# A change to a kernel

A Trainium2 kernel in raw Bass. Each change is traced through the code before it is run; then its result is given, and at the end why.

## The inputs

From the reference program:

~~~python
kernel_name = 'mk_adj_resnorm_d4_adj_r2_6e0825'
~~~

The reference program's inputs, by name, type and shape:

~~~text
x: float32 [8, 1024, 64]
adj: float32 [1024, 1024]
L0_gnn_H: float32 [1024, 64]
L0_gnn_W: float32 [64, 64]
L0_gnn_W_ind: float32 [64, 64]
L0_gnn_a_node: float32 [64]
L0_gnn_a_gn: float32 [64]
L0_gnn_a_ge: float32 [64]
L0_gnn_fcW: float32 [64, 128]
L0_gnn_fcb: float32 [128]
L0_gnn_av: float32 [128]
L1_gnn_Wh: float32 [8, 64, 128]
L1_gnn_bh: float32 [8, 128]
L1_gnn_W_out: float32 [1024, 64]
L1_gnn_b_out: float32 [64]
L2_gnn_intervention_value: float32 [1, 64]
L2_gnn_W1: float32 [64, 128]
L2_gnn_b1: float32 [64]
L2_gnn_W2: float32 [64, 64]
L2_gnn_b2: float32 [64]
L3_gnn_W: float32 [64, 64]
L3_gnn_a: float32 [128]
~~~

## The kernel

This version passes the check below. Parts that the changes do not touch are left out, as marked.

~~~python
from contextlib import ExitStack
import numpy as np
import concourse.bass as bass
from concourse import mybir
F32 = mybir.dt.float32
F16 = mybir.dt.float16
BF16 = mybir.dt.bfloat16
I32 = mybir.dt.int32
ACT = mybir.ActivationFunctionType
ALU = mybir.AluOpType
AX = mybir.AxisListType
P = 128
B, N, D = 8, 1024, 64
NT = N // P
HEADS, HID = 8, 128
E = 64
HALF = 512
NEG = -1.0e30
LOWEST = -3.0e38
SPLIT = 4096.0
LN_PEAK = 10.397207708
EPS = 1e-5
FREE = 1
# ... lines 24 to 26 left out
    def sb(self, name, shape, dt=F32):
        return self.ctx.enter_context(self.nc.sbuf_tensor(self.tag + name, shape, dt))
# ... lines 29 to 38 left out
def cols(i, width=P):
    return slice(i * width, (i + 1) * width)
def apart(eng, c):
    eng.sem_inc(c["passed"], 1)
# ... lines 43 to 106 left out
def l0_prepare(nc, w, X, st):
    with ExitStack() as ctx:
# ... lines 109 to 140 left out
        S = {k: m.sem("l0_" + k) for k in (
            "projected", "slope", "lrelu", "h_copied", "masked", "nmax", "alpha_exp", "alpha_inv", "alpha", "alphaT_ps",
            "alphaT", "agg_ps", "agg", "agg_exp", "agg_relu", "he", "edge_ps", "q", "Tse", "beta_t", "beta32",
            "beta_hi", "beta", "se_ps", "c_lg", "c_max", "c_sub", "c_exp", "c_sum", "c_inv", "c_inv2", "c_ready",
            "cT_ps", "cT_hi", "batch")}
        with nc.Block() as block:
# ... lines 147 to 185 left out
                    dve.tensor_tensor(out=lg[:, :], in0=psN[:, :], in1=lg[:, :], op=ALU.max).then_inc(S["lrelu"], 1)
# ... lines 187 to 275 left out
            def _(pe):
                pe.sem_inc(S["projected"], FREE)
                ident = st["ident"]
# ... lines 279 to 344 left out
                    dve.tensor_scalar(out=st["neg"][:, t, :], in0=adj[:, t % 2, :], scalar1=0.0, scalar2=NEG,
                                      op0=ALU.is_equal, op1=ALU.mult).then_inc(deg_part, 1)
# ... lines 347 to 395 left out
        S = {k: m.sem("edge_" + k) for k in ("beta", "coef", "v", "exp", "relu", "elu", "y", "summed", "g")}
# ... lines 397 to 512 left out
        S = {k: m.sem("comb_" + k) for k in ("staged", "tr", "indT", "fc", "tanh", "diff", "w", "w1", "gN", "d", "d2", "d3", "x")}
# ... lines 514 to 518 left out
                    pool.tensor_copy(indb[:, :, :], IND[:, :, b, :]).then_inc(S["staged"], 1)
                    pool.tensor_copy(gb[:, :], gT[:, b, :]).then_inc(S["staged"], 1)
# ... lines 521 to 593 left out
BIAS, SCALE_P, SCALE_N, WOUT = HID, HID + 1, HID + 2, HID + 3
def l1_prepare(nc, w, c, X, st):
    with ExitStack() as ctx:
# ... lines 597 to 604 left out
        S = {k: m.sem("l1p_" + k) for k in ("x_hi", "x_lo", "m_ps", "m_abs", "m_max", "pow2", "inv", "scale", "ms",
                                            "m_hi", "m_lo", "mask", "xt_ps", "xt_act", "xt_dve")}
        XP, M12, tab = st["XP"], st["M12"], st["tab"]
        with nc.Block() as block:
# ... lines 609 to 616 left out
            def _(dve):
# ... lines 618 to 622 left out
                dve.scalar_tensor_tensor(out=xp[:, :, D:2 * D], in0=x, scalar=SPLIT, in1=xp[:, :, 0:D],
                                         op0=ALU.mult, op1=ALU.subtract).then_inc(S["x_lo"], 1)
                dve.wait_ge(S["m_abs"], 1)
                dve.tensor_reduce(out=top[:, 0, :], in_=Ms[:, :, :], axis=AX.X, op=ALU.max).then_inc(S["m_abs"], 1)
# ... lines 627 to 633 left out
                dve.reciprocal(top[:, 3, :], top[:, 2, :]).then_inc(S["inv"], 1)
                dve.wait_ge(loaded, 16 * 6)
                dve.tensor_copy(tab[:, :, BIAS], bh[:, :]).then_inc(S["scale"], 1)
                dve.tensor_scalar(out=tab[:, :, SCALE_P], in0=top[:, 2, :], scalar1=2.0 ** -20, scalar2=None,
                                  op0=ALU.mult).then_inc(S["scale"], 1)
                dve.tensor_scalar(out=tab[:, :, SCALE_N], in0=top[:, 2, :], scalar1=-(2.0 ** -20), scalar2=None,
                                  op0=ALU.mult).then_inc(S["scale"], 1)
# ... lines 641 to 657 left out
            def _(pool):
                pool.memset(st["H2"][:, :, :, :], 0.0).then_inc(S["mask"], 1)
# ... lines 660 to 678 left out
            def _(act):
                act.wait_ge(S["m_ps"], 1)
                act.activation(Ms[:, :, :], psM[:, :, :], ACT.Abs).then_inc(S["m_abs"], 1)
                for b in range(B):
                    act.wait_ge(S["xt_ps"], b + 1)
                    act.activation(st["XT1"][D:P, b, :], psX[b % 2][0:D, :], ACT.Copy).then_inc(S["xt_act"], 1)
                    act.activation(st["XT1"][0:D, b, :], psX[b % 2][0:D, :], ACT.Copy).then_inc(S["xt_act"], 1)
def l1_heads(nc, c, st):
    U = B * HEADS
    with ExitStack() as ctx:
        m = Mem(nc, ctx)
        XT1, XT2, XP, M12, H2, tab, ident = (st[k] for k in ("XT1", "XT2", "XP", "M12", "H2", "tab", "ident"))
        neg = c["neg"]
        TQ = [m.sb(f"TQ{q}", [P, TAB]) for q in range(2)]
        GT = [m.sb(f"GT{q}", [P, N], F16) for q in range(2)]
        gg = m.sb("gg", [P, NT, P], F16)
        Z = m.sb("Z1", [P, 4, N])
        mx = m.sb("mx1", [P, 4])
        nb = m.sb("nb1", [P, 4])
        rs = [m.sb(f"rs{q}", [P, NT]) for q in range(2)]
        rinv = m.sb("rinv", [P, 4])
# ... lines 700 to 705 left out
        psS = [m.ps(f"psS{i}", [P, N]) for i in range(2)]
        psE = [m.ps(f"psE{i}", [P, HALF]) for i in range(2)]
# ... lines 708 to 710 left out
        S = {k: m.sem("l1_" + k) for k in (
            "table", "g_ps", "g_hi", "g_lo", "gt_ps", "gt", "scores", "masked", "bias", "exps", "transposed", "hi", "lo",
            "o_ps", "rinv", "r_ps", "r_copied", "o_scaled", "y_ps", "y_biased", "y", "h2_ps", "h2")}
        def bh(u):
            return (u // HEADS, u % HEADS)
        with nc.Block() as block:
            @block.gpsimd
            def _(pool):
                def stage(u, q):
                    pool.tensor_copy(TQ[q][:, :], tab[:, u % HEADS, :]).then_inc(S["table"], 1)
                def unit(u, q, first=False, last=False):
                    if not first:
                        pool.wait_ge(S["h2_ps"], 2 * u)
                    if not last:
                        stage(u + 1, 1 - q)
# ... lines 726 to 731 left out
            def _(pe):
# ... lines 733 to 743 left out
                def scores(u, q, t):
                    b, _ = bh(u)
                    for xt, first in ((XT1, True), (XT2, False)):
                        for hf in range(2):
                            last = pe.matmul(psS[t % 2][:, cols(hf, HALF)], GT[q][:, cols(t)], xt[:, b, cols(hf, HALF)],
                                             start=first, stop=not first)
                    last.then_inc(S["scores"], 1)
                def transpose(u, t, first=False):
                    g = NT * u + t
                    pe.wait_ge(S["exps"], g + 1)
                    for k in range(2):
                        if not (first and t == 0):
                            pe.wait_ge(S["lo"], 2 * g - 1 + k)
                        for j in range(4):
                            last = pe.transpose(psE[k][:, cols(j)], Z[:, t % 4, cols(4 * k + j)], ident[:, :])
                        last.then_inc(S["transposed"], 1)
                def attend(u, half, j0):
                    b, _ = bh(u)
                    for j in range(j0, j0 + 4):
                        pe.matmul(psA[:, :], XP[:, j, b, :], EH[half][:, j, :], start=(j == 0), stop=False)
                        last = pe.matmul(psA[:, :], XP[:, j, b, :], EL[half][:, j, :], start=False, stop=(j == NT - 1))
                    if j0:
                        last.then_inc(S["o_ps"], 1)
                def spread_sums(i):
                    pe.wait_ge(S["rinv"], i + 1)
                    for t in range(4):
                        last = pe.matmul(psB[:, cols(t)], rinv[:, t:t + 1].broadcast_to([P, P]), ident[:, :],
# ... lines 771 to 776 left out
                    pe.wait_ge(S["y"], i + 1)
                    for t in range(4):
                        last = pe.matmul(psB[:, cols(t, D)], yr[:, cols(t)], TQ[q][:, WOUT:WOUT + D],
                                         start=True, stop=True)
                    last.then_inc(S["h2_ps"], 1)
                def unit(u, q, first=False, last=False):
                    for t in range(NT):
                        if t < NT - 2:
                            pe.wait_ge(S["masked"], NT * u + t + 1)
                            scores(u, q, t + 2)
                        elif not last:
                            if t == NT - 2:
                                pe.wait_ge(S["gt"], u + 2)
                            pe.wait_ge(S["masked"], NT * u + t + 1)
# ... lines 791 to 799 stand in the diff
                                pe.wait_ge(S["h2"], 2 * u - 1)
                            if not last:
                                g_product(u + 1)
                        if t == 2 and not first:
                            if not last:
                                pe.wait_ge(S["g_lo"], u + 2)
                            else:
                                pe.wait_ge(S["h2"], 2 * u - 1)
                            spread_sums(2 * u - 1)
                        if t == 3:
                            if not first:
                                times_w(2 * u - 1, 1 - q)
                                pe.wait_ge(S["r_copied"], 2 * u)
                            if not last:
                                g_transpose(u + 1)
                        if t == 4 and not first:
                            if not last:
                                pe.wait_ge(S["gt"], u + 2)
                            times_wout(2 * u - 1, 1 - q)
                        if t == 5:
                            if not first:
                                pe.wait_ge(S["y_biased"], 2 * u)
                            pe.wait_ge(S["lo"], 16 * u + 8)
                            attend(u, 0, 0)
                        if t == 6:
                            attend(u, 0, 4)
                            if not first:
                                pe.wait_ge(S["h2"], 2 * u)
                            else:
                                pe.wait_ge(S["gt"], u + 2)
# ... lines 830 to 836 stand in the diff
                scores(0, 0, 0)
                scores(0, 0, 1)
                unit(0, 0, first=True)
                with pe.Fori(0, U // 2 - 1) as i:
                    unit(2 * i + 1, 1)
                    unit(2 * i + 2, 0)
                unit(U - 1, 1, last=True)
                times_wout(2 * U - 2, 1)
                pe.wait_ge(S["lo"], 16 * U)
                attend(U - 1, 1, 0)
                attend(U - 1, 1, 4)
                pe.wait_ge(S["h2"], 2 * U - 1)
                spread_sums(2 * U - 1)
# ... lines 850 to 852 left out
            def _(act):
                def exps(u, q, t):
                    act.wait_ge(S["bias"], NT * u + t + 1)
                    act.activation(Z[:, t % 4, :], Z[:, t % 4, :], ACT.Exp, bias=nb[:, t % 4:t % 4 + 1],
                                   scale=TQ[q][:, SCALE_P:SCALE_P + 1], accum_out=rs[q][:, t:t + 1])\
                        .then_inc(S["exps"], 1)
                def high(u, t, first=False):
                    g = NT * u + t
                    half = t // 4
                    if t % 4 == 0 and not first:
                        act.wait_ge(S["o_ps"], 2 * u + half - 1)
                    for k in range(2):
                        act.wait_ge(S["transposed"], 2 * g + k + 1)
                        act.activation(EH[half][:, 4 * k:4 * k + 4, cols(t % 4)],
                                       psE[k][:, :].rearrange("p (j n) -> p j n", n=P), ACT.Copy).then_inc(S["hi"], 1)
                def g_high(u):
                    act.wait_ge(S["g_ps"], u + 1)
                    act.activation(gg[:, :, 0:D], psB[:, :].rearrange("p (t f) -> p t f", f=D), ACT.Copy,
                                   scale=1.0 / SPLIT).then_inc(S["g_hi"], 1)
                def g_copy(u, q):
                    act.wait_ge(S["gt_ps"], u + 1)
                    act.activation(GT[q][:, :], psB16, ACT.Copy).then_inc(S["gt"], 1)
                def copy_sums(i):
                    act.wait_ge(S["r_ps"], i + 1)
                    act.activation(Rs[:, :], psB[:, :], ACT.Copy, scale=1.0 / SPLIT).then_inc(S["r_copied"], 1)
                def add_bias(i, q):
                    act.wait_ge(S["y_ps"], i + 1)
                    act.activation(yb[:, :], psA[:, :], ACT.Identity, bias=TQ[q][:, BIAS:BIAS + 1])\
                        .then_inc(S["y_biased"], 1)
                def unit(u, q, first=False, last=False):
                    for t in range(NT):
                        if t < NT - 1:
                            exps(u, q, t + 1)
                        elif not last:
                            exps(u + 1, 1 - q, 0)
                        high(u, t, first)
                        if t == 1 and not last:
                            g_high(u + 1)
                        if t == 2 and not first:
                            copy_sums(2 * u - 1)
                        if t == 3:
                            if not first:
                                add_bias(2 * u - 1, 1 - q)
                            if not last:
                                g_copy(u + 1, 1 - q)
                        if t == 6:
                            copy_sums(2 * u)
                        if t == 7:
                            add_bias(2 * u, q)
# ... lines 902 to 912 left out
            def _(dve):
                def mask(u, q, t):
                    g = NT * u + t
                    dve.wait_ge(S["scores"], g + 1)
                    apart(dve, c)
                    dve.tensor_tensor_reduce(out=Z[:, t % 4, :], in0=psS[t % 2][:, :], in1=neg[:, t, :], scale=1.0,
                                             scalar=LOWEST, op0=ALU.add, op1=ALU.max,
                                             accum_out=mx[:, t % 4:t % 4 + 1]).then_inc(S["masked"], 1)
                    if t == 0:
                        dve.wait_ge(S["table"], u + 1)
                    dve.wait_ge(S["masked"], g + 1)
                    dve.tensor_scalar(out=nb[:, t % 4:t % 4 + 1], in0=mx[:, t % 4:t % 4 + 1],
                                      scalar1=TQ[q][:, SCALE_N:SCALE_N + 1], scalar2=LN_PEAK,
                                      op0=ALU.mult, op1=ALU.add).then_inc(S["bias"], 1)
                def low(u, t):
                    g = NT * u + t
                    half = t // 4
                    for k in range(2):
                        dve.wait_ge(S["hi"], 2 * g + k + 1)
                        dve.tensor_tensor(out=EL[half][:, 4 * k:4 * k + 4, cols(t % 4)],
                                          in0=psE[k][:, :].rearrange("p (j n) -> p j n", n=P),
                                          in1=EH[half][:, 4 * k:4 * k + 4, cols(t % 4)],
                                          op=ALU.subtract).then_inc(S["lo"], 1)
# ... lines 936 to 940 left out
                def invert(i, q, half):
                    dve.wait_ge(S["exps"], 4 * i + 4)
                    dve.reciprocal(rinv[:, :], rs[q][:, 4 * half:4 * half + 4]).then_inc(S["rinv"], 1)
                def scale(i):
                    dve.wait_ge(S["r_copied"], i + 1)
                    dve.wait_ge(S["o_ps"], i + 1)
                    dve.tensor_tensor(out=OT[:, :], in0=psA[:, :], in1=Rs[:, :], op=ALU.mult).then_inc(S["o_scaled"], 1)
                def lrelu(i):
                    dve.wait_ge(S["y_biased"], i + 1)
                    dve.scalar_tensor_tensor(out=yr[:, :], in0=yb[:, :], scalar=0.01, in1=yb[:, :],
                                             op0=ALU.mult, op1=ALU.max).then_inc(S["y"], 1)
                def add_h2(i, u, half):
                    b = u // HEADS
                    dst = H2[:, 4 * half:4 * half + 4, b, :]
                    dve.wait_ge(S["h2_ps"], i + 1)
                    dve.tensor_tensor(out=dst, in0=dst, in1=psB[:, 0:4 * D].rearrange("p (t f) -> p t f", f=D),
                                      op=ALU.add).then_inc(S["h2"], 1)
                def unit(u, q, first=False, last=False):
                    for t in range(NT):
                        if t < NT - 2:
                            mask(u, q, t + 2)
                        elif not last:
                            mask(u + 1, 1 - q, t - NT + 2)
                        low(u, t)
                        if t == 0 and not first:
                            add_h2(2 * u - 2, u - 1, 0)
                            invert(2 * u - 1, 1 - q, 1)
                        if t == 1 and not last:
                            g_low(u + 1)
                        if t == 2 and not first:
                            scale(2 * u - 1)
                        if t == 3 and not first:
                            lrelu(2 * u - 1)
                        if t == 4 and not first:
                            add_h2(2 * u - 1, u - 1, 1)
                        if t == 5:
                            invert(2 * u, q, 0)
                        if t == 6:
                            scale(2 * u)
                        if t == 7:
                            lrelu(2 * u)
                g_low(0)
                mask(0, 0, 0)
                mask(0, 0, 1)
                unit(0, 0, first=True)
                with dve.Fori(0, U // 2 - 1) as i:
                    unit(2 * i + 1, 1)
                    unit(2 * i + 2, 0)
                unit(U - 1, 1, last=True)
                add_h2(2 * U - 2, U - 1, 0)
                invert(2 * U - 1, 1, 1)
                scale(2 * U - 1)
                lrelu(2 * U - 1)
# ... lines 994 to 1200 stand in the diff
        H2 = m.sb("H2", [P, NT, B, D])
        bout = m.sb("bout", [P, D])
        with ExitStack() as inner:
            mi = Mem(nc, inner)
            st = dict(c, H2=H2, XT1=mi.sb("XT1", [P, B, N], F16), XT2=mi.sb("XT2", [P, B, N], F16),
                      XP=mi.sb("XP", [P, NT, B, 2 * D], F16), M12=mi.sb("M12", [P, HEADS, D], F16),
                      tab=mi.sb("tab", [P, HEADS, TAB]))
            l1_prepare(nc, w, c, X, st)
            l1_heads(nc, c, st)
        load(nc, [(bout[:, :], w["bout"].partition_broadcast(P))], "bout")
        attention(nc, c, X, "dot", H2, {"bout": bout})
def layer2(nc, w, c, X):
    STEPS, PAIRS = 3, B // 2
    with ExitStack() as ctx:
# ... lines 1215 to 1223 left out
        psE, psH, psT, psN = (m.ps(k, [P, N]) for k in ("psE2", "psH2", "psT2", "psN2"))
        zeroed, copied, loaded = m.sem("l2_zeroed"), m.sem("l2_copied"), m.sem("l2_loaded")
        adj_loaded = m.sem("l2_adj_loaded")
        S = {k: m.sem("l2_" + k) for k in ("vt0_ps", "vt0", "eff_ps", "eff", "h_ps", "h", "v_ps", "vt", "v")}
        with nc.Block() as block:
# ... lines 1229 to 1233 left out
            def _(sp):
# ... lines 1235 to 1238 left out
                for k in range(2):
                    blk = slice(k * D, k * D + D)
                    for dst, src in ((W1a[blk, blk], w["W1T"][0:D, :]), (W1b[blk, blk], w["W1T"][D:2 * D, :]),
                                     (W2[blk, blk], w["W2T"]), (b1[blk, :], w["b1"]), (b2[blk, :], w["b2"]),
                                     (b2r[:, k, :], w["b2row"].partition_broadcast(P))):
                        sp.dma_start(dst, src).then_inc(loaded, 16)
# ... lines 1245 to 1250 left out
            def _(dve):
                dve.sem_inc(S["v"], FREE)
                dve.tensor_copy(V[:, :, :, :], X[:, :, :, :]).then_inc(copied, 1)
                dve.wait_ge(loaded, 16 * 20)
                for p in range(PAIRS):
                    dve.wait_ge(S["vt0_ps"], p + 1)
                    dve.tensor_copy(VT[:, p, :], (psE, psH, psT, psN)[p][:, :]).then_inc(S["vt0"], 1)
                with dve.Fori(0, STEPS) as s:
                    for p in range(PAIRS):
                        i = PAIRS * s + p
                        dve.wait_ge(S["v_ps"], i + 1 + FREE)
                        dve.tensor_scalar(out=VT[:, p, :], in0=psT[:, :], scalar1=b2[:, 0:1], scalar2=None, op0=ALU.add)\
                            .then_inc(S["vt"], 1)
                        dve.tensor_tensor(out=V[:, :, 2 * p:2 * p + 2, :].rearrange("p t b f -> p t (b f)"),
                                          in0=psN[:, :].rearrange("p (t c) -> p t c", c=P),
                                          in1=b2r[:, :, :].rearrange("p b f -> p (b f)").unsqueeze(1)
                                          .broadcast_to([P, NT, P]), op=ALU.add).then_inc(S["v"], 1)
                dve.wait_ge(S["v"], STEPS * PAIRS + FREE)
                dve.tensor_tensor(out=X[:, :, :, :].rearrange("p t b f -> p (t b f)"),
                                  in0=X[:, :, :, :].rearrange("p t b f -> p (t b f)"),
                                  in1=V[:, :, :, :].rearrange("p t b f -> p (t b f)"), op=ALU.add).then_inc(copied, 1)
            @block.tensor
            def _(pe):
                pe.sem_inc(S["v_ps"], FREE)
# ... lines 1275 to 1298 left out
                def output(s, p):
# ... lines 1300 to 1306 left out
                    last.then_inc(S["v_ps"], 1)
# ... lines 1308 to 1316 left out
            def _(act):
                act.sem_inc(S["eff"], FREE)
                with act.Fori(0, STEPS) as s:
                    for p in range(PAIRS):
                        i = PAIRS * s + p
                        act.wait_ge(S["eff_ps"], i + 1)
                        act.activation(EF[:, :], psE[:, :], ACT.Copy).then_inc(S["eff"], 1)
                        act.wait_ge(S["h_ps"], i + 1)
                        act.wait_ge(S["v_ps"], i + FREE)
                        act.activation(HT[:, :], psH[:, :], ACT.Relu, bias=b1[:, 0:1]).then_inc(S["h"], 1)
def layer3(nc, w, c, X):
    with ExitStack() as ctx:
        m = Mem(nc, ctx)
        W3T, W3 = m.sb("W3T", [D, D]), m.sb("W3", [D, D])
        a3 = m.sb("a3", [D, 2])
        a3b = m.sb("a3b", [D, 2, P])
        A = [m.sb(f"A{k}", [D, P]) for k in range(2)]
        with ExitStack() as inner:
# ... lines 1335 to 1337 left out
            with nc.Block() as block:
                @block.sync
                def _(sp):
                    for dst, src in ((W3T[:, :], w["W3T"]), (W3[:, :], w["W3"]), (a3[:, :], w["a3"])):
                        sp.dma_start(dst, src).then_inc(loaded, 16)
                @block.vector
                def _(dve):
# ... lines 1345 to 1347 left out
                    for k in range(2):
                        dve.tensor_scalar(out=a3b[:, k, :], in0=a3b[:, k, :], scalar1=a3[:, k:k + 1], scalar2=None,
                                          op0=ALU.mult).then_inc(rep, 1)
                    dve.wait_ge(a_ps, 1)
                    for k in range(2):
                        dve.tensor_copy(A[k][:, :], psA[:, k, :]).then_inc(done, 1)
# ... lines 1354 to 1361 left out
def build(nc, w, out, layers=(0, 1, 2, 3)):
    with ExitStack() as ctx:
        m = Mem(nc, ctx)
        X = m.sb("X", [P, NT, B, D])
        c = {"ident": m.sb("ident", [P, P]), "ident16": m.sb("ident16", [P, P], F16),
             "built": m.sem("ident_built"), "passed": m.sem("passed"),
             "neg": m.sb("neg", [P, NT, N], BF16)}
# ... lines 1369 to 1377 left out
        with nc.Block() as block:
            @block.sync
            def _(sp):
                sp.dma_start(out, X[:, :, :, :]).then_inc(stored, 16)
# ... lines 1382 to 1419 left out
~~~

## The check

Each version is built for the chip and then run in the instruction-level simulator with its race detector on. The run must end, and the outputs must be finite and agree with the reference within bounds. A version can fail by a data race, a semaphore race, a deadlock, NaN or inf, wrong values, a read of memory that it has not written, or a refusal by the build. The simulator fills memory that was never written with NaN and refuses most reads of bytes that still belong to an earlier tile.

## Change 1, to the kernel above

~~~diff
--- before.py
+++ after.py
@@ -791,9 +791,10 @@
                             scores(u + 1, 1 - q, t - NT + 2)
                         transpose(u, t, first)
                         if t == 0 and not first:
+                            pe.wait_ge(S["lo"], 16 * u)
+                            pe.wait_ge(S["y_biased"], 2 * u - 1)
+                            attend(u - 1, 1, 0)
                             times_wout(2 * u - 2, 1 - q)
-                            pe.wait_ge(S["lo"], 16 * u)
-                            attend(u - 1, 1, 0)
                         if t == 1:
                             if not first:
                                 attend(u - 1, 1, 4)
@@ -830,7 +831,6 @@
                             spread_sums(2 * u)
                         if t == 7:
                             times_w(2 * u, q)
-                            pe.wait_ge(S["y_biased"], 2 * u + 1)
                 g_product(0)
                 g_transpose(0)
                 pe.wait_ge(S["gt"], 1)
@@ -994,207 +994,299 @@
                 add_h2(2 * U - 1, U - 1, 1)
 def attention(nc, c, X, kind, src, wts):
     dot = kind == "dot"
+    AHEAD = 2 if dot else 3
     with ExitStack() as ctx:
         m = Mem(nc, ctx, kind + "_")
         neg, ident = c["neg"], c["ident"]
-        Xb = m.sb("Xb", [P, NT, D])
-        Tb = m.sb("Tb", [D, N])
-        Hb = m.sb("Hb", [P, NT, D])
+        Xb = [m.sb(f"Xb{q}", [P, NT, D]) for q in range(2)]
+        Tb = [m.sb(f"Tb{q}", [D, N]) for q in range(2)]
+        Hb = Xb if dot else [m.sb(f"Hb{q}", [P, NT, D]) for q in range(2)]
         Z = m.sb("Z2", [P, 4, N])
-        L = None if dot else m.sb("L2s", [P, 2, N])
+        Z1 = None if dot else m.sb("Z1s", [P, 2, N])
+        Z2 = None if dot else m.sb("Z2s", [P, 2, N])
         mx = m.sb("mx2", [P, 4])
         na = m.sb("na2", [P, 4])
-        nb = m.sb("nb2", [P, 4])
-        rs = m.sb("rs2", [P, 2, NT])
-        e1 = m.sb("e1", [P, 2, NT])
+        nm = m.sb("nm2", [P, 4])
+        nb = m.sb("nb2", [P, 4, 2])
+        rs = [m.sb(f"rs2{q}", [P, NT]) for q in range(2)]
+        ri = m.sb("ri2", [P, NT])
+        e1 = [m.sb(f"e1{q}", [P, NT, 2]) for q in range(2)]
         ET = m.sb("ET", [P, 2, NT, P])
         o = m.sb("o2", [P, NT, D])
+        oe = m.sb("o2e", [P, NT, D])
         o2 = m.sb("o2b", [P, NT, D])
         psS = [m.ps(f"psT{i}", [P, N]) for i in range(2)]
         psE = [m.ps(f"psU{i}", [P, HALF]) for i in range(2)]
         psO = m.ps("psO", [P, NT, D])
         psV = m.ps("psV", [P, HALF])
         S = {k: m.sem("at_" + k) for k in (
-            "staged", "t_ps", "t", "v_ps", "v", "e1", "scores", "masked", "na", "slope", "lrelu", "bias", "exps",
-            "transposed", "ev0", "ev1", "o_ps", "rinv", "o1", "o2", "oexp", "o3", "x")}
+            "staged", "t_ps", "t", "v_ps", "v", "e1_ps", "e1", "e2_ps", "scores", "masked", "na", "nm", "bias", "exps",
+            "joined", "transposed", "ev0", "ev1", "o_ps", "rinv", "o1", "o2", "oexp", "o3", "x")}
+        weights_ready = S["exps"] if dot else S["joined"]
+        def phases(eng, unit):
+            unit(0, 0, first=True)
+            with eng.Fori(0, B // 2 - 1) as i:
+                unit(2 * i + 1, 1)
+                unit(2 * i + 2, 0)
+            unit(B - 1, 1, last=True)
         with nc.Block() as block:
             @block.gpsimd
             def _(pool):
-                with pool.Fori(0, B) as b:
-                    pool.wait_ge(S["o_ps"], NT * b + FREE)
-                    pool.tensor_copy(Xb[:, :, :], src[:, :, b, :]).then_inc(S["staged"], 1)
+                def stage(b, q):
+                    pool.tensor_copy(Xb[q][:, :, :], src[:, :, b, :]).then_inc(S["staged"], 1)
+                def add_x(b):
+                    pool.wait_ge(S["o3"], b + 1)
+                    pool.tensor_tensor(out=X[:, :, b, :], in0=X[:, :, b, :], in1=o2[:, :, :], op=ALU.add)\
+                        .then_inc(S["x"], 1)
+                def unit(b, q, first=False, last=False):
+                    if not first:
+                        pool.wait_ge(S["o_ps"], NT * b)
+                    if not last:
+                        stage(b + 1, 1 - q)
+                    if not first:
+                        add_x(b - 1)
+                pool.sem_inc(S["x"], FREE)
+                stage(0, 0)
+                phases(pool, unit)
+                add_x(B - 1)
             @block.tensor
             def _(pe):
-                pe.sem_inc(S["o_ps"], FREE)
-                with pe.Fori(0, B) as b:
-                    pe.wait_ge(S["staged"], b + 1)
-                    pe.wait_ge(S["masked"], NT * b + FREE)
-                    apart(pe, c)
-                    for t in range(NT):
-                        last = pe.transpose(psS[0][0:D, cols(t)], Xb[:, t, :], ident[:, :])
+                def prepare_x(b, q, half, first=False):
+                    if half == 0:
+                        pe.wait_ge(S["staged"], b + 1)
+                    if not first or half:
+                        if half == 0 and not dot:
+                            pe.wait_ge(S["e1"], 2 * b)
+                        else:
+                            pe.wait_ge(S["t"], 2 * b + half)
+                        apart(pe, c)
+                    for t in range(4):
+                        last = pe.transpose(psV[0:D, cols(t)], Xb[q][:, 4 * half + t, :], ident[:, :])
                     last.then_inc(S["t_ps"], 1)
-                    pe.wait_ge(S["t"], b + 1)
-                    if not dot:
-                        pe.wait_ge(S["v"], b + FREE)
-                        for t in range(NT):
-                            last = pe.matmul(psV[:, cols(t, D)], Tb[:, cols(t)], wts["W3T"][:, :], start=True, stop=True)
-                        last.then_inc(S["v_ps"], 1)
-                        for t in range(NT):
-                            last = pe.matmul(psS[1][:, t:t + 1], Tb[:, cols(t)], wts["A"][0][:, 0:1], start=True, stop=True)
-                        last.then_inc(S["scores"], 1)
-                        for hf in range(2):
-                            last = pe.matmul(psS[0][:, cols(hf, HALF)], wts["A"][1][:, :], Tb[:, cols(hf, HALF)],
-                                             start=True, stop=True)
-                        last.then_inc(S["scores"], 1)
-                    def scores(t):
-                        for hf in range(2):
-                            last = pe.matmul(psS[t % 2][:, cols(hf, HALF)], Tb[:, cols(t)], Tb[:, cols(hf, HALF)],
-                                             start=True, stop=True)
-                        last.then_inc(S["scores"], 1)
-                    def attend(t):
+                def prepare_v(b, q):
+                    pe.wait_ge(S["t"], 2 * b + 2)
+                    for t in range(NT):
+                        last = pe.matmul(psV[:, cols(t, D)], Tb[q][:, cols(t)], wts["W3T"][:, :], start=True, stop=True)
+                    last.then_inc(S["v_ps"], 1)
+                def prepare_e(b, q, early=False):
+                    pe.wait_ge(S["v"], b + 1)
+                    for t in range(NT):
+                        last = pe.matmul(psV[:, t:t + 1], Tb[q][:, cols(t)], wts["A"][0][:, 0:1], start=True, stop=True)
+                    last.then_inc(S["e1_ps"], 1)
+                    if not early:
+                        pe.wait_ge(S["masked"], NT * (b - 1))
+                    for hf in range(2):
+                        last = pe.matmul(psS[q][:, cols(hf, HALF)], wts["A"][1][:, :], Tb[q][:, cols(hf, HALF)],
+                                         start=True, stop=True)
+                    last.then_inc(S["e2_ps"], 1)
+                def scores(q, t):
+                    for hf in range(2):
+                        last = pe.matmul(psS[t % 2][:, cols(hf, HALF)], Tb[q][:, cols(t)], Tb[q][:, cols(hf, HALF)],
+                                         start=True, stop=True)
+                    last.then_inc(S["scores"], 1)
+                def attend(b, q, t, early=False):
+                    g = NT * b + t
+                    pe.wait_ge(S["ev0"], g + 1)
+                    pe.wait_ge(S["ev1"], g + 1)
+                    if t == 0 and not early:
+                        pe.wait_ge(S["o1"], b)
+                    for j in range(NT):
+                        last = pe.matmul(psO[:, t, :], ET[:, t % 2, j, :], Hb[q][:, j, :],
+                                         start=(j == 0), stop=(j == NT - 1))
+                    last.then_inc(S["o_ps"], 1)
+                def unit(b, q, first=False, last=False):
+                    for t in range(NT):
                         g = NT * b + t
-                        pe.wait_ge(S["ev0"], g + 1 + FREE)
-                        pe.wait_ge(S["ev1"], g + 1 + FREE)
-                        if t == 0:
-                            pe.wait_ge(S["o1"], b + FREE)
-                            pe.wait_ge(S["v"], b + 1 + FREE)
-                        for j in range(NT):
-                            last = pe.matmul(psO[:, t, :], ET[:, t % 2, j, :], Hb[:, j, :],
-                                             start=(j == 0), stop=(j == NT - 1))
-                        last.then_inc(S["o_ps"], 1)
-                    if dot:
-                        scores(0)
-                        scores(1)
-                    for t in range(NT):
-                        g = NT * b + t
-                        if dot and t + 2 < NT:
-                            pe.wait_ge(S["masked"], g + 1 + FREE)
-                            scores(t + 2)
-                        pe.wait_ge(S["exps"], g + 1)
+                        if dot:
+                            if t + 2 < NT:
+                                pe.wait_ge(S["masked"], g + 1)
+                                scores(q, t + 2)
+                            elif not last:
+                                if t + 2 == NT:
+                                    pe.wait_ge(S["t"], 2 * b + 4)
+                                pe.wait_ge(S["masked"], g + 1)
+                                scores(1 - q, t + 2 - NT)
+                        if t == 0 and not first:
+                            attend(b - 1, 1 - q, NT - 1)
+                        pe.wait_ge(weights_ready, g + 1)
                         for k in range(2):
-                            pe.wait_ge(S[f"ev{k}"], g + FREE)
+                            if not (first and t == 0):
+                                pe.wait_ge(S[f"ev{k}"], g)
                             for j in range(4):
-                                last = pe.transpose(psE[k][:, cols(j)], Z[:, t % 4, cols(4 * k + j)], ident[:, :])
-                            last.then_inc(S["transposed"], 1)
+                                end = pe.transpose(psE[k][:, cols(j)], Z[:, t % 4, cols(4 * k + j)], ident[:, :])
+                            end.then_inc(S["transposed"], 1)
                         if t:
-                            attend(t - 1)
-                    attend(NT - 1)
+                            attend(b, q, t - 1, first)
+                        if not last:
+                            if t in (1, 2):
+                                prepare_x(b + 1, 1 - q, t - 1)
+                            if t == 3 and not dot:
+                                prepare_v(b + 1, 1 - q)
+                            if t == 4 and not dot:
+                                prepare_e(b + 1, 1 - q, first)
+                prepare_x(0, 0, 0, True)
+                prepare_x(0, 0, 1, True)
+                if dot:
+                    pe.wait_ge(S["t"], 2)
+                    scores(0, 0)
+                    scores(0, 1)
+                else:
+                    prepare_v(0, 0)
+                    prepare_e(0, 0, True)
+                phases(pe, unit)
+                attend(B - 1, 1, NT - 1)
             @block.scalar
             def _(act):
-                act.sem_inc(S["v"], FREE)
-                act.sem_inc(S["ev0"], FREE)
-                with act.Fori(0, B) as b:
-                    act.wait_ge(S["t_ps"], b + 1)
-                    act.activation(Tb[:, :], psS[0][0:D, :], ACT.Copy).then_inc(S["t"], 1)
+                def copy_t(b, q, half):
+                    act.wait_ge(S["t_ps"], 2 * b + half + 1)
+                    act.activation(Tb[q][:, cols(half, HALF)], psV[0:D, :], ACT.Copy).then_inc(S["t"], 1)
+                def copy_v(b, q):
+                    act.wait_ge(S["v_ps"], b + 1)
+                    act.activation(Hb[q][:, :, :], psV[:, :].rearrange("p (t f) -> p t f", f=D), ACT.Copy)\
+                        .then_inc(S["v"], 1)
+                def exps(b, q, t, early=False):
+                    g = NT * b + t
+                    r = t % 4
+                    act.wait_ge(S["bias"], g + 1)
                     if dot:
-                        act.wait_ge(S["o_ps"], NT * b + FREE)
-                        act.activation(Hb[:, :, :], Xb[:, :, :], ACT.Copy).then_inc(S["v"], 1)
-                    else:
-                        act.wait_ge(S["v_ps"], b + 1)
-                        act.wait_ge(S["o_ps"], NT * b + FREE)
-                        act.activation(Hb[:, :, :], psV[:, :].rearrange("p (t f) -> p t f", f=D), ACT.Copy)\
-                            .then_inc(S["v"], 1)
-                    def exps(t):
+                        act.activation(Z[:, r, :], Z[:, r, :], ACT.Exp, bias=nb[:, r, 0:1],
+                                       accum_out=rs[q][:, t:t + 1]).then_inc(S["exps"], 1)
+                        return
+                    if not early:
+                        act.wait_ge(S["joined"], g - 1)
+                        apart(act, c)
+                    act.activation(Z1[:, t % 2, :], Z[:, r, :], ACT.Exp, bias=nb[:, r, 0:1])
+                    act.activation(Z2[:, t % 2, :], Z[:, r, :], ACT.Exp, bias=nb[:, r, 1:2], scale=0.2)\
+                        .then_inc(S["exps"], 1)
+                def exp_o(b):
+                    act.wait_ge(S["o1"], b + 1)
+                    act.activation(oe[:, :, :], o[:, :, :], ACT.Exp).then_inc(S["oexp"], 1)
+                def unit(b, q, first=False, last=False):
+                    for t in range(NT):
                         g = NT * b + t
-                        if not dot:
-                            if t == 0:
-                                act.wait_ge(S["e1"], 2 * b + 2)
-                            act.wait_ge(S["masked"], g + 1 + FREE)
-                            act.activation(L[:, t % 2, :], Z[:, t % 4, :], ACT.Identity, scale=0.2,
-                                           bias=e1[:, 1, t:t + 1]).then_inc(S["slope"], 1)
-                            act.wait_ge(S["lrelu"], g + 1)
-                        act.wait_ge(S["bias"], g + 1)
-                        act.activation(Z[:, t % 4, :], Z[:, t % 4, :], ACT.Exp, bias=nb[:, t % 4:t % 4 + 1],
-                                       accum_out=rs[:, 0, t:t + 1]).then_inc(S["exps"], 1)
-                    exps(0)
-                    for t in range(NT):
-                        g = NT * b + t
-                        if t + 1 < NT:
-                            exps(t + 1)
+                        ahead = t + AHEAD - 1
+                        if ahead < NT:
+                            exps(b, q, ahead)
+                        elif not last:
+                            exps(b + 1, 1 - q, ahead - NT)
                         act.wait_ge(S["transposed"], 2 * g + 1)
-                        if t >= 2:
-                            act.wait_ge(S["o_ps"], g - 1 + FREE)
+                        if not (first and t < 2):
+                            act.wait_ge(S["o_ps"], g - 1)
                         act.activation(ET[:, t % 2, 0:4, :], psE[0][:, :].rearrange("p (j n) -> p j n", n=P), ACT.Copy)\
                             .then_inc(S["ev0"], 1)
-                    if not dot:
-                        act.wait_ge(S["o1"], b + 1 + FREE)
-                        act.activation(o2[:, :, :], o[:, :, :], ACT.Exp).then_inc(S["oexp"], 1)
+                        if t in (1, 2) and not last:
+                            copy_t(b + 1, 1 - q, t - 1)
+                        if t == 3 and not last and not dot:
+                            copy_v(b + 1, 1 - q)
+                        if t == 1 and not first and not dot:
+                            exp_o(b - 1)
+                copy_t(0, 0, 0)
+                copy_t(0, 0, 1)
+                if not dot:
+                    copy_v(0, 0)
+                for t in range(AHEAD - 1):
+                    exps(0, 0, t, early=True)
+                phases(act, unit)
+                if not dot:
+                    exp_o(B - 1)
             @block.vector
             def _(dve):
-                dve.sem_inc(S["masked"], FREE)
-                dve.sem_inc(S["o1"], FREE)
-                dve.sem_inc(S["ev1"], FREE)
-                with dve.Fori(0, B) as b:
-                    if not dot:
-                        dve.wait_ge(S["scores"], 2 * b + 2)
-                        dve.tensor_copy(e1[:, 0, :], psS[1][:, 0:NT]).then_inc(S["e1"], 1)
-                        dve.tensor_scalar(out=e1[:, 1, :], in0=psS[1][:, 0:NT], scalar1=0.2, scalar2=None, op0=ALU.mult)\
-                            .then_inc(S["e1"], 1)
+                def copy_e1(b, q):
+                    dve.wait_ge(S["e1_ps"], b + 1)
+                    dve.tensor_copy(e1[q][:, :, 0], psV[:, 0:NT]).then_inc(S["e1"], 1)
+                    dve.tensor_scalar(out=e1[q][:, :, 1], in0=psV[:, 0:NT], scalar1=0.2, scalar2=None, op0=ALU.mult)\
+                        .then_inc(S["e1"], 1)
+                def mask(b, q, t):
+                    g = NT * b + t
+                    r = slice(t % 4, t % 4 + 1)
+                    if dot:
+                        dve.wait_ge(S["scores"], g + 1)
+                    elif t == 0:
+                        dve.wait_ge(S["e2_ps"], b + 1)
+                    apart(dve, c)
+                    dve.tensor_tensor_reduce(out=Z[:, t % 4, :], in0=psS[t % 2 if dot else q][:, :],
+                                             in1=neg[:, t, :], scale=1.0, scalar=LOWEST, op0=ALU.add, op1=ALU.max,
+                                             accum_out=mx[:, r]).then_inc(S["masked"], 1)
+                    dve.wait_ge(S["masked"], g + 1)
+                    if dot:
+                        dve.tensor_scalar(out=nb[:, t % 4, 0:1], in0=mx[:, r], scalar1=-1.0, scalar2=None, op0=ALU.mult)\
+                            .then_inc(S["bias"], 1)
+                        return
+                    if t == 0:
                         dve.wait_ge(S["e1"], 2 * b + 2)
-                    def mask(t):
+                    dve.tensor_scalar(out=na[:, r], in0=mx[:, r], scalar1=e1[q][:, t, 0:1], scalar2=-1.0,
+                                      op0=ALU.add, op1=ALU.mult).then_inc(S["na"], 1)
+                    dve.wait_ge(S["na"], g + 1)
+                    dve.scalar_tensor_tensor(out=nm[:, r], in0=na[:, r], scalar=0.2, in1=na[:, r],
+                                             op0=ALU.mult, op1=ALU.min).then_inc(S["nm"], 1)
+                    dve.wait_ge(S["nm"], g + 1)
+                    dve.tensor_scalar(out=nb[:, t % 4, :], in0=e1[q][:, t, :], scalar1=nm[:, r], scalar2=None,
+                                      op0=ALU.add).then_inc(S["bias"], 1)
+                def join(b, q, t):
+                    g = NT * b + t
+                    dve.wait_ge(S["exps"], g + 1)
+                    dve.scalar_tensor_tensor(out=Z[:, t % 4, :], in0=Z1[:, t % 2, :], scalar=1.0, in1=Z2[:, t % 2, :],
+                                             op0=ALU.mult, op1=ALU.max,
+                                             accum_out=rs[q][:, t:t + 1]).then_inc(S["joined"], 1)
+                def normalise(b, q):
+                    dve.wait_ge(weights_ready, NT * b + NT)
+                    dve.reciprocal(ri[:, :], rs[q][:, :]).then_inc(S["rinv"], 1)
+                    dve.wait_ge(S["rinv"], b + 1)
+                    dve.wait_ge(S["o_ps"], NT * b + NT)
+                    dve.tensor_tensor(out=o[:, :, :], in0=psO[:, :, :],
+                                      in1=ri[:, :].unsqueeze(2).broadcast_to([P, NT, D]), op=ALU.mult)\
+                        .then_inc(S["o1"], 1)
+                def finish(b):
+                    if dot:
+                        dve.wait_ge(S["o1"], b + 1)
+                        dve.tensor_tensor(out=oe[:, :, :], in0=o[:, :, :],
+                                          in1=wts["bout"][:, :].unsqueeze(1).broadcast_to([P, NT, D]), op=ALU.add)\
+                            .then_inc(S["o2"], 1)
+                    else:
+                        dve.wait_ge(S["oexp"], b + 1)
+                        dve.tensor_scalar(out=oe[:, :, :], in0=oe[:, :, :], scalar1=1.0, scalar2=-1.0, op0=ALU.min,
+                                          op1=ALU.add).then_inc(S["o2"], 1)
+                    dve.wait_ge(S["o2"], b + 1)
+                    dve.wait_ge(S["x"], b + FREE)
+                    apart(dve, c)
+                    if dot:
+                        dve.scalar_tensor_tensor(out=o2[:, :, :], in0=oe[:, :, :], scalar=0.01, in1=oe[:, :, :],
+                                                 op0=ALU.mult, op1=ALU.max).then_inc(S["o3"], 1)
+                    else:
+                        dve.scalar_tensor_tensor(out=o2[:, :, :], in0=o[:, :, :], scalar=0.0, in1=oe[:, :, :],
+                                                 op0=ALU.max, op1=ALU.add).then_inc(S["o3"], 1)
+                def unit(b, q, first=False, last=False):
+                    for t in range(NT):
                         g = NT * b + t
-                        r = slice(t % 4, t % 4 + 1)
-                        if dot:
-                            dve.wait_ge(S["scores"], g + 1)
-                        apart(dve, c)
-                        dve.tensor_tensor_reduce(out=Z[:, t % 4, :], in0=psS[t % 2 if dot else 0][:, :],
-                                                 in1=neg[:, t, :], scale=1.0, scalar=LOWEST, op0=ALU.add, op1=ALU.max,
-                                                 accum_out=mx[:, r]).then_inc(S["masked"], 1)
-                        dve.wait_ge(S["masked"], g + 1 + FREE)
-                        if dot:
-                            dve.tensor_scalar(out=nb[:, r], in0=mx[:, r], scalar1=-1.0, scalar2=None, op0=ALU.mult)\
-                                .then_inc(S["bias"], 1)
-                            return
-                        dve.tensor_scalar(out=na[:, r], in0=mx[:, r], scalar1=e1[:, 0, t:t + 1], scalar2=-1.0,
-                                          op0=ALU.add, op1=ALU.mult).then_inc(S["na"], 1)
-                        dve.wait_ge(S["na"], g + 1)
-                        dve.scalar_tensor_tensor(out=nb[:, r], in0=na[:, r], scalar=0.2, in1=na[:, r],
-                                                 op0=ALU.mult, op1=ALU.min).then_inc(S["bias"], 1)
-                    def lrelu(t):
-                        g = NT * b + t
-                        dve.wait_ge(S["slope"], g + 1)
-                        dve.scalar_tensor_tensor(out=Z[:, t % 4, :], in0=Z[:, t % 4, :], scalar=e1[:, 0, t:t + 1],
-                                                 in1=L[:, t % 2, :], op0=ALU.add, op1=ALU.max).then_inc(S["lrelu"], 1)
-                    mask(0)
-                    mask(1)
-                    if not dot:
-                        lrelu(0)
-                    for t in range(NT):
-                        g = NT * b + t
-                        if t + 2 < NT:
-                            mask(t + 2)
-                        if not dot and t + 1 < NT:
-                            lrelu(t + 1)
+                        if t + AHEAD < NT:
+                            mask(b, q, t + AHEAD)
+                        elif not last:
+                            mask(b + 1, 1 - q, t + AHEAD - NT)
+                        if not dot:
+                            if t + 1 < NT:
+                                join(b, q, t + 1)
+                            elif not last:
+                                join(b + 1, 1 - q, 0)
+                        if t == 0 and not first:
+                            normalise(b - 1, 1 - q)
                         dve.wait_ge(S["transposed"], 2 * g + 2)
-                        if t >= 2:
-                            dve.wait_ge(S["o_ps"], g - 1 + FREE)
+                        if not (first and t < 2):
+                            dve.wait_ge(S["o_ps"], g - 1)
                         dve.tensor_copy(ET[:, t % 2, 4:8, :], psE[1][:, :].rearrange("p (j n) -> p j n", n=P))\
                             .then_inc(S["ev1"], 1)
-                    dve.wait_ge(S["exps"], NT * b + NT)
-                    dve.reciprocal(rs[:, 1, :], rs[:, 0, :]).then_inc(S["rinv"], 1)
-                    dve.wait_ge(S["rinv"], b + 1)
-                    dve.wait_ge(S["o_ps"], NT * b + NT + FREE)
-                    dve.tensor_tensor(out=o[:, :, :], in0=psO[:, :, :],
-                                      in1=rs[:, 1, :].unsqueeze(2).broadcast_to([P, NT, D]), op=ALU.mult)\
-                        .then_inc(S["o1"], 1)
-                    dve.wait_ge(S["o1"], b + 1 + FREE)
-                    if dot:
-                        dve.tensor_tensor(out=o[:, :, :], in0=o[:, :, :],
-                                          in1=wts["bout"][:, :].unsqueeze(1).broadcast_to([P, NT, D]), op=ALU.add)\
-                            .then_inc(S["o2"], 1)
-                        dve.wait_ge(S["o2"], b + 1)
-                        dve.scalar_tensor_tensor(out=o2[:, :, :], in0=o[:, :, :], scalar=0.01, in1=o[:, :, :],
-                                                 op0=ALU.mult, op1=ALU.max).then_inc(S["o3"], 1)
-                    else:
-                        dve.wait_ge(S["oexp"], b + 1)
-                        dve.tensor_scalar(out=o[:, :, :], in0=o[:, :, :], scalar1=0.0, scalar2=None, op0=ALU.max)\
-                            .then_inc(S["o2"], 1)
-                        dve.wait_ge(S["o2"], b + 1)
-                        dve.scalar_tensor_tensor(out=o2[:, :, :], in0=o2[:, :, :], scalar=-1.0, in1=o[:, :, :],
-                                                 op0=ALU.add, op1=ALU.min).then_inc(S["o3"], 1)
-                    dve.wait_ge(S["o3"], b + 1)
-                    dve.tensor_tensor(out=X[:, :, b, :], in0=X[:, :, b, :], in1=o2[:, :, :], op=ALU.add)\
-                        .then_inc(S["x"], 1)
+                        if t == 4 and not last and not dot:
+                            copy_e1(b + 1, 1 - q)
+                        if t == 2 and not first:
+                            finish(b - 1)
+                if not dot:
+                    copy_e1(0, 0)
+                for t in range(AHEAD):
+                    mask(0, 0, t)
+                if not dot:
+                    join(0, 0, 0)
+                phases(dve, unit)
+                normalise(B - 1, 1)
+                finish(B - 1)
 def layer1(nc, w, c, X):
     with ExitStack() as ctx:
         m = Mem(nc, ctx)
~~~

### Trace

1. The diff, in its order:
   - l1_heads PE, `t == 0`: `attend(u - 1, 1, 0)` moves ahead of `times_wout(2 * u - 2, 1 - q)`, with a new `y_biased` wait. Touches psA, psB, EH/EL[1].
   - l1_heads PE, `t == 7`: the wait `y_biased >= 2 * u + 1` goes.
   - attention buffers: Xb, Tb, Hb, rs, e1 become pairs; Hb is Xb for dot; Z1, Z2, nm, ri, oe are new; L goes. PSUM shapes stay.
   - Semaphores: e1_ps, e2_ps, nm, joined come; slope, lrelu go.
   - Pool: `stage`, `add_x` on X. PE: `prepare_x/v/e`, `scores`, `attend`, all pipelined over batches. ACT: `copy_t`, `copy_v`, two Exp per tile, `exp_o`. DVE: `copy_e1`, `mask`, `join`, `normalise`, `finish`.

2. psA in l1. Does `attend` overwrite y before ACT has read it? `add_bias(i)` raises y_biased to i+1. For i = 2u-2 that is 2u-1, exactly the new wait: unit 1 waits 1, unit 63 waits 125. After unit 63 the tail runs `times_wout(2U-2)`, which waits `S["y"]` at 2U-1. `lrelu` raises y only after y_biased reached that value. The removed wait is therefore implied before the tail's `attend`.

3. Does the swap close a cycle? lo 16u needs `low(u-1,7)`, which needs ACT's `high(u-1,7)`, which needs transposes from PE unit u-1. y_biased 2u-1 needs y_ps from `times_w` at t=7. None needs h2_ps 2u-1. DVE reaches `add_h2(2u-2)` after `mask(u,2)` and `low(u,0)`, whose scores and transposes PE issues before the swap. No cycle.

4. Pool and Xb. `stage(b+1,1-q)` overwrites the buffer of b-1 after o_ps >= 8b. Attend 7 of b-1 brings o_ps to 8b, so dot's use of Xb as Hb is safe. PE needs staged b+2 at unit b, t=1; o_ps 8b comes at its t=0. `add_x(b-1)` follows the stage and touches another batch of X, even should src be X. The Trainium skill's GPSIMD page warns that cores drift between Pool instructions, but every access here keeps its own partitions.

5. psV, one bank. Unit b, next batch b' = b+1:
   - half 0 waits e1 >= 2b' (non-dot) or t >= 2b' (dot): last readers done.
   - half 1 waits t >= 2b'+1, `prepare_v` t >= 2b'+2, `prepare_e` v >= b'+1.
   - Prologue: half 0 has no wait for a reader of psV, only staged >= 1; half 1 waits t >= 1.
   
   Each reader finishes before the next write. For b'=1 half 0 waits e1 >= 2, which `copy_e1(0,0)` supplies.

6. Tb and psS. `copy_t` follows transposes issued after all uses of Tb[1-q] in b-1; the TensorE page states matmuls complete in program order. Dot scores g+2 wait masked g+1; crossing a batch, they wait t >= 2b+4, the count after both halves. Non-dot `prepare_e(b')` waits masked >= 8(b'-1), so b'-2, the last user of psS[q'], is masked. For b'=1 the bank pair psS[1] is fresh.

7. Z slots. Dot: at step t `mask(t+2)` overwrites the tile of t-2, whose transposes DVE awaited. Non-dot: `mask(t+3)` overwrites t-1, awaited one step earlier with 2(g-1)+2. nb, mx and nm slots are then free too, as transposed implies joined implies exps.

8. Z1/Z2, two slots. `exps(g)` waits joined >= g-1, so `join(g-2)` is done; g=0,1 are the early calls and g=2 waits 1. The Z1 Exp has no increment; exps is raised by the following Exp. The Trainium skill describes ScalarE as a strict FIFO queue, and the join reads after the later instruction. It does not separately say that its completions are ordered, but overlapped streams of one pipeline give no overtaking here.

9. Non-dot liveness at step t: ACT `exps(t+2)` needs bias and joined g+1, both from DVE step t-1. DVE `join(t+1)` needs exps from ACT step t-1. At the boundary, PE prepares e at t=4, DVE copies e1 at t=4 and masks b+1 tile 0 at t=5, ACT does exps at t=6, DVE joins at t=7. `prepare_e` needs v from ACT t=3. No wait points forward.

10. Output side. `attend(b,0)` waits o1 >= b before psO is reused. DVE `normalise(b-1)` at t=0 waits o_ps 8b, supplied before PE's transposes of that step. `exp_o(b-1)` at ACT t=1 precedes `finish(b-1)` at DVE t=2. `finish(b)` waits x >= b+1; Pool's FREE gives 1 for b=0, `add_x(0)` gives 2. ET slots wait o_ps >= g-1, skipped only for g=0,1. rs[1-q] is rewritten from ACT t=7, after a bias issued behind the awaited reciprocal.

11. Tail: unit 7, then PE attend 63, `normalise`, `exp_o`, `finish`, `add_x(7)`. All counts reached: o_ps 64, o1 8, o3 8. Loops cover units 1..6 in three trips.

12. Values. exp is monotone, so exp(lrelu(x)-M) = max(exp(x-M), exp(0.2x-M)); nb holds e1+nm and 0.2e1+nm, with nm = min(na, 0.2na) = -M. Both exponents stay at or below 0 up to rounding. Could a fully masked row break it? There Z is about -1e30 and 0.2Z+nb1 keeps a rounding residue near 1e22 if the affine is fused, giving inf or 0. That needs a node without neighbours; the adjacency is in left-out inputs, so this stays a risk. ELU: max(o,0)+min(exp o,1)-1, correct. Dot keeps its formula.

13. Does `join`'s `accum_out` add, or reduce with `op1` (max)? A sum is needed in rs. The Trainium skill does not say for this instruction; nothing printed decides it against a sum. Operands are SBUF fp32, legal. `tensor_scalar` on [P,2] with a [P,1] pointer is legal.

14. Space: the non-dot growth is about 32 KiB over small residents (X 16, neg 16, Z 16 KiB), far from the limit. PSUM: 4+4+2+2+2+2 = 16 KiB, as before. Names differ from one another.

15. Weighing: no certain fault. The riskiest new access is the overwrite of Z slot (t-1)%4 by `mask(t+3)`, closed by `dve.wait_ge(S["transposed"], 2 * g + 2)` of the prior step. Open risks are the accumulator's operation (F) and isolated rows (E). The forecast is a pass.

Verdict before the run: it passes the check (chance of passing: 80 in 100).

### Result

The version passed the check.

## Why change 1 passed

A near version failed with a data race:

~~~text
RaceCondition: Single-core race (core 0)
WRITE(add_Z1s) without proper synchronization with prior op READ(add_Z1s) which is DVE instruction #4570, but this WRITE is only synchronized with DVE instructions through #4569.
[cut]
~~~

From that version to this one:

~~~diff
--- before.py
+++ after.py
@@ -1145,5 +1145,5 @@
                     act.activation(Hb[q][:, :, :], psV[:, :].rearrange("p (t f) -> p t f", f=D), ACT.Copy)\
                         .then_inc(S["v"], 1)
-                def exps(b, q, t):
+                def exps(b, q, t, early=False):
                     g = NT * b + t
                     r = t % 4
@@ -1153,4 +1153,7 @@
                                        accum_out=rs[q][:, t:t + 1]).then_inc(S["exps"], 1)
                         return
+                    if not early:
+                        act.wait_ge(S["joined"], g - 1)
+                        apart(act, c)
                     act.activation(Z1[:, t % 2, :], Z[:, r, :], ACT.Exp, bias=nb[:, r, 0:1])
                     act.activation(Z2[:, t % 2, :], Z[:, r, :], ACT.Exp, bias=nb[:, r, 1:2], scale=0.2)\
@@ -1183,5 +1186,5 @@
                     copy_v(0, 0)
                 for t in range(AHEAD - 1):
-                    exps(0, 0, t)
+                    exps(0, 0, t, early=True)
                 phases(act, unit)
                 if not dot:
~~~

The easiest place to break was the two-slot scratch `Z1`/`Z2`. ScalarE's `exps(g)` rewrites slot `t % 2`, which VectorE's `join(g-2)` reads.

No other ACT wait orders that pair. In DVE step t the code issues `mask(t + 3)` and then `join(t + 1)`, so `bias >= g + 1` ends just before `join(g-2)`. The previous step's `transposed` wait implies `joined` only through `join(g-3)`, one join short.

The near version had only those waits. Its message fits: the write to `add_Z1s` was synchronized with DVE through #4569 while the read is #4570. The read is likely the join that follows the last bias instruction, since the message gives no tile.

The passing version adds `act.wait_ge(S["joined"], g - 1)`. Joins raise the count once per tile in order, so g-1 means that tiles 0 to g-2 are joined. Only g=0 and g=1 skip it through `early=True`, and their slots have no earlier reader; g=2 waits for 1. The wait closes no cycle: `join(g-2)` needs `exps(g-2)`, already issued, and stands two DVE steps before `join(g)`, which needs `exps(g)`.

The rule, from the message, is that a write must be synchronized with the prior read on another engine. The distances come from the code.

On a chip. No chip run of this version is shown, and a pass in the simulator leaves that open.

The trace in hindsight. The forecast was right. Step 8 decided it: it names the `joined` wait, the reader `join(g-2)` and the two early calls. Step 15 gives `mask(t+3)` on Z as the riskiest access, while the near run shows Z1 as the place that breaks.

False: step 14, "about 32 KiB"; the non-dot growth is about 18 KiB (Xb 2, Tb 4, Hb 2, Z1 and Z2 less L 8, oe 2). Step 10, "rs[1-q] is rewritten from ACT t=7", holds for dot; in the non-dot path DVE's `join` writes it.

The pass settles, in the simulator, step 13's doubt about `accum_out` to within the check's bounds, and step 12's masked-row doubt for these inputs. Step 12 rested on left-out inputs, step 13 on no stated rule.

To carry over. When a scratch pair filled by one engine and read by another is run further ahead, count which reader each existing wait proves finished; here the bias wait stopped one join short of the reader of the reused slot.
